# A change to a kernel

A Trainium2 kernel in Tile for eight cores. Each change is traced through the code before it is run; then its result is given, and at the end why.

## The inputs

From the reference program:

~~~python
kernel_name = 'mk_adj_ffn_d1_adj_r2_b35186'
~~~

The reference program's inputs, by name, type and shape, before any split over the cores:

~~~text
x: bfloat16 [10000, 128]
adj: bfloat16 [10000, 10000]
L0_gnn_item_feat: bfloat16 [10000, 128]
L0_gnn_W_item: bfloat16 [128, 128]
L0_gnn_b_item: bfloat16 [128]
L0_gnn_W_user: bfloat16 [128, 128]
L0_gnn_b_user: bfloat16 [128]
L0_ffn_Wg: bfloat16 [128, 8]
L0_ffn_bg: bfloat16 [8]
L0_ffn_bias: bfloat16 [8]
L0_ffn_W1: bfloat16 [8, 128, 256]
L0_ffn_b1: bfloat16 [8, 256]
L0_ffn_W2: bfloat16 [8, 256, 128]
L0_ffn_b2: bfloat16 [8, 128]
~~~

## The kernel

This version passes the check below.

~~~python
import concourse.tile as tile
from concourse import mybir, bass
from concourse.expressions import smin, smax
from concourse.masks import make_identity
BF = mybir.dt.bfloat16
F32 = mybir.dt.float32
U32 = mybir.dt.uint32
ACTF = mybir.ActivationFunctionType
ALU = mybir.AluOpType
R = 1264
PRE = 112
QW = 2496
GROUPS = [(0, 128), (112, 512), (624, 512), (1136, 128)]
CHUNKS = [[(0, 20), (20, 19)], [(0, 10), (10, 10), (20, 10), (30, 9)],
          [(0, 10), (10, 10), (20, 10), (30, 9)], [(0, 20), (20, 19)]]
TILE0 = [0, 1, 5, 9]
EPS = 1e-5
def input_shard_spec():
    return {}
def kernel(tc, ins, outs):
    nc = tc.nc
    adj, x, F = ins["adj"], ins["x"], ins["L0_gnn_item_feat"]
    out = outs[0]
    pid = nc.sync.partition_id()
    pid_a = nc.scalar.partition_id()
    row0 = nc.sync.snap(smax(pid * R - PRE, 0), min_val=0, max_val=7 * R - PRE)
    rowN = nc.sync.snap(pid * R, min_val=0, max_val=7 * R)
    f0 = nc.scalar.snap(smin(pid_a * 5, 34), min_val=0, max_val=34)
    from contextlib import ExitStack
    with ExitStack() as es:
        cpool = es.enter_context(tc.sbuf_pool(name="const", bufs=1))
        apool = es.enter_context(tc.sbuf_pool(name="adjp", bufs=3))
        tpool = es.enter_context(tc.sbuf_pool(name="tp", bufs=2))
        wpool = es.enter_context(tc.sbuf_pool(name="work", bufs=2))
        hpool = es.enter_context(tc.sbuf_pool(name="hid", bufs=4))
        ps_g = es.enter_context(tc.psum_pool(name="psg", bufs=2))
        ps_h = es.enter_context(tc.psum_pool(name="psh", bufs=2))
        ps_y = es.enter_context(tc.psum_pool(name="psy", bufs=2))
        ps_m = es.enter_context(tc.psum_pool(name="psm", bufs=2))
        def C(shape, dt, name):
            return cpool.tile(shape, dt, name=name)
        ident = C([128, 128], BF, "ident")
        make_identity(nc, ident[:])
        iota = C([128, 8], F32, "iota")
        for e in range(8):
            nc.gpsimd.memset(iota[:, e:e + 1], float(e))
        mhalf = C([128, 10], F32, "mhalf")
        nc.gpsimd.memset(mhalf[:], -0.5)
        fsh = C([128, 12, 128], BF, "fsh")
        nc.gpsimd.memset(fsh[:, 10:12, :], 0.0)
        w4 = C([128, 2, 128], BF, "w4")
        nc.scalar.dma_start(out=w4[:, 0, :], in_=ins["L0_gnn_W_item"][:, :])
        for a in range(4):
            src = F[bass.ds(f0 * 64 + a * QW, 320), :].rearrange("(j i t) d -> i j (t d)", j=5, t=2)
            nc.scalar.dma_start(out=fsh[32 * a:32 * a + 32, 0:10, :].rearrange("p (j t) d -> p j (t d)", t=2), in_=src)
        nc.scalar.dma_start(out=fsh[96:104, 10:12, :], in_=F[4 * QW:10000, :].rearrange("(i t) d -> i t d", t=2))
        bi = C([128, 128], BF, "bi")
        nc.gpsimd.dma_start(out=bi[:], in_=ins["L0_gnn_b_item"][None, :].broadcast_to([128, 128]))
        xt = C([128, 10, 128], BF, "xt")
        nc.sync.dma_start(out=xt[:, 0, :], in_=x[bass.ds(row0, 128), :])
        nc.sync.dma_start(out=xt[:, 1:10, :], in_=x[bass.ds(rowN, 1152), :].rearrange("(j p) d -> p j d", p=128))
        nc.gpsimd.dma_start(out=w4[:, 1, :], in_=ins["L0_gnn_W_user"][:, :])
        brow = C([17, 128], BF, "brow")
        nc.gpsimd.dma_start(out=brow[0:16, :], in_=ins["L0_ffn_b1"][:, :].rearrange("e (c p) -> (e c) p", c=2))
        nc.gpsimd.dma_start(out=brow[16:17, :], in_=ins["L0_gnn_b_user"][None, :])
        b2 = C([8, 128], BF, "b2")
        nc.gpsimd.dma_start(out=b2[:], in_=ins["L0_ffn_b2"][:, :])
        wg = C([128, 8], BF, "wg")
        nc.gpsimd.dma_start(out=wg[:], in_=ins["L0_ffn_Wg"][:, :])
        gb2 = C([128, 2, 8], BF, "gb2")
        nc.gpsimd.dma_start(out=gb2[:, 0, :], in_=ins["L0_ffn_bg"][None, :].broadcast_to([128, 8]))
        nc.gpsimd.dma_start(out=gb2[:, 1, :], in_=ins["L0_ffn_bias"][None, :].broadcast_to([128, 8]))
        gb = C([128, 8], F32, "gb")
        nc.gpsimd.tensor_add(out=gb[:], in0=gb2[:, 0, :], in1=gb2[:, 1, :])
        zt = C([128, 40, 64], BF, "zt")
        nc.gpsimd.memset(zt[:], 0.0)
        W1 = C([128, 8, 256], BF, "W1")
        W2 = C([128, 16, 128], BF, "W2")
        hall = C([128, 8, 1280], BF, "hall")
        recv = [C([128, 8, n], BF, f"recv{i}") for i, (_, n) in enumerate(GROUPS)]
        WT = C([128, 2, 128], BF, "WT")
        for i in range(2):
            p = ps_m.tile([128, 128], BF, name="tp_ps")
            nc.tensor.transpose(p[:], w4[:, i, :], ident[:])
            nc.scalar.copy(out=WT[:, i, :], in_=p[:])
        fT = C([128, 12, 128], BF, "fT")
        for k in range(3):
            p = ps_m.tile([128, 4, 128], BF, name="tp_ps")
            for q in range(4):
                nc.tensor.transpose(p[:, q, :], fsh[:, 4 * k + q, :], ident[:])
            nc.scalar.copy(out=fT[:, 4 * k:4 * k + 4, :], in_=p[:])
        hsh = C([128, 1280], BF, "hsh")
        h39 = C([128, 2, 128], BF, "h39")
        for k in range(3):
            p = ps_h.tile([128, 4, 128], F32, name="ph")
            for q in range(4):
                nc.tensor.matmul(p[:, q, :], lhsT=fT[:, 4 * k + q, :], rhs=WT[:, 0, :], start=True, stop=True)
            n = 4 if k < 2 else 2
            nc.vector.tensor_tensor(out=hsh[:, 512 * k:512 * k + 128 * n].rearrange("p (s d) -> p s d", d=128),
                                    in0=p[:, 0:n, :], in1=bi[:].unsqueeze(1).broadcast_to([128, n, 128]), op=ALU.add)
            if k == 2:
                nc.vector.tensor_tensor(out=h39[:], in0=p[:, 2:4, :],
                                        in1=bi[:].unsqueeze(1).broadcast_to([128, 2, 128]), op=ALU.add)
        with tc.collective(replica_groups=[list(range(8))], shared_outs=[hall[:]] + [r[:] for r in recv], sems=5) as cc:
            inc = cc.remote_dma_broadcast_einops(hall[:], hsh[:], remote_sem=cc.sems[0], repeat="R p f -> S p R f")
            cc.wait_inc(cc.sems[0], inc, acquire=[hall[:]])
            def hblk(b, t):
                s, j = (b // 5, b % 5) if b < 35 else (7, b - 34)
                return hall[:, s, (j * 2 + t) * 128:(j * 2 + t + 1) * 128]
            def layernorm(src, nt, tag):
                st = wpool.tile([128, nt, 6], F32, name=f"st{tag}")
                mv = wpool.tile([128, nt, 2], F32, name=f"mv{tag}")
                for j in range(nt):
                    nc.vector.bn_stats(out=st[:, j, :], in_=src(j))
                for j in range(nt):
                    nc.vector.bn_aggr(out=mv[:, j, :], in_=st[:, j, :])
                rs = wpool.tile([128, nt, 2], F32, name=f"rs{tag}")
                nc.gpsimd.tensor_scalar(out=mv[:, :, 1:2], in0=mv[:, :, 1:2], scalar1=EPS, scalar2=None, op0=ALU.add)
                nc.gpsimd.tensor_tensor(out=rs[:, :, 0:1], in0=mv[:, :, 1:2], in1=mhalf[:, 0:nt].unsqueeze(2), op=ALU.pow)
                nc.vector.scalar_tensor_tensor(out=rs[:, :, 1:2], in0=mv[:, :, 0:1], scalar=-1.0, in1=rs[:, :, 0:1], op0=ALU.mult, op1=ALU.mult)
                xn = wpool.tile([128, nt, 128], BF, name=f"xn{tag}")
                for j in range(nt):
                    nc.scalar.activation(out=xn[:, j, :], in_=src(j), func=ACTF.Identity, bias=rs[:, j, 1:2], scale=rs[:, j, 0:1])
                return xn
            def transpose_tiles(xn, nt, dst):
                for k in range(0, nt, 4):
                    m = min(4, nt - k)
                    p = ps_m.tile([128, m, 128], BF, name="tp_ps")
                    for q in range(m):
                        nc.tensor.transpose(p[:, q, :], xn[:, k + q, :], ident[:])
                    nc.scalar.copy(out=dst[:, k * 128:(k + m) * 128].rearrange("p (s d) -> p s d", d=128), in_=p[:])
            xnT = C([128, 1280], BF, "xnT")
            xn1 = layernorm(lambda j: xt[:, j, :], 10, "a")
            transpose_tiles(xn1, 10, xnT)
            b1T = C([128, 17], F32, "b1T")
            p = ps_m.tile([128, 17], BF, name="tp_ps")
            nc.tensor.transpose(p[:], brow[:], ident[0:17, 0:17])
            nc.scalar.copy(out=b1T[:], in_=p[:])
            TZ = C([128, 40, 64], BF, "TZ")
            def row(goff):
                return row0 if goff == 0 else rowN + (goff - PRE)
            for g, (goff, U) in enumerate(GROUPS):
                nt, nblk = U // 128, U // 32
                G = ps_g.tile([128, U], F32, name="G")
                nc.tensor.matmul(G[:], lhsT=WT[:, 1, :], rhs=xnT[:, TILE0[g] * 128:TILE0[g] * 128 + U], start=True, stop=False)
                for ci, (b0, nb) in enumerate(CHUNKS[g]):
                    at = apool.tile([128, nblk, nb * 64], BF, name="at")
                    for a in range(4):
                        c0 = a * QW + b0 * 64
                        nc.sync.dma_start(out=at[32 * a:32 * a + 32],
                                          in_=adj[bass.ds(row(goff), U), c0:c0 + nb * 64].rearrange("(n u) j -> u n j", u=32))
                    if g == 0 and ci == 0:
                        nc.sync.dma_start(out=zt[96:128, 0:4, 0:16],
                                          in_=adj[bass.ds(row0, 128), 4 * QW:10000].rearrange("(n u) j -> u n j", u=32))
                        nc.sync.dma_start(out=zt[96:128, 4:40, 0:16],
                                          in_=adj[bass.ds(rowN, 1152), 4 * QW:10000].rearrange("(n u) j -> u n j", u=32))
                        nc.scalar.dma_start(out=W1[:], in_=ins["L0_ffn_W1"][:, :, :].rearrange("e d h -> d e h"))
                        nc.scalar.dma_start(out=W2[:], in_=ins["L0_ffn_W2"][:, :, :].rearrange("e (c p) d -> p (e c) d", p=128))
                    T = tpool.tile([128, nblk, nb, 32, 2], BF, name="T")
                    half = (nb + 1) // 2
                    for s0, s1 in ((0, half), (half, nb)):
                        nc.vector.transpose(T[:, :, s0:s1].rearrange("p n b u t -> p n (b u t)").bitcast(U32),
                                            at[:, :, s0 * 64:s1 * 64].bitcast(U32))
                    for b in range(nb):
                        for t in range(2):
                            nc.tensor.matmul(G[:], lhsT=hblk(b0 + b, t), rhs=T[:, :, b, :, t], start=False, stop=False)
                    if g == 0 and ci == 0:
                        nc.vector.transpose(TZ[:].rearrange("p n j -> p (n j)").bitcast(U32),
                                            zt[:].rearrange("p n j -> p (n j)").bitcast(U32))
                TZv = TZ[:].rearrange("p n (u t) -> p n u t", t=2)
                for t in range(2):
                    nc.tensor.matmul(G[:], lhsT=h39[:, t, :], rhs=TZv[:, TILE0[g] * 4:TILE0[g] * 4 + nblk, :, t], start=False, stop=(t == 1))
                rT = wpool.tile([128, U], BF, name="rT")
                nc.scalar.activation(out=rT[:], in_=G[:], func=ACTF.Relu, bias=b1T[:, 16:17], scale=1.0)
                pr = ps_m.tile([128, nt, 128], BF, name="tp_ps")
                for j in range(nt):
                    nc.tensor.transpose(pr[:, j, :], rT[:, j * 128:(j + 1) * 128], ident[:])
                x1 = wpool.tile([128, nt, 128], F32, name="x1")
                nc.vector.tensor_tensor(out=x1[:], in0=xt[:, TILE0[g]:TILE0[g] + nt, :], in1=pr[:], op=ALU.add)
                xn2 = layernorm(lambda j: x1[:, j, :], nt, "b")
                xT2 = wpool.tile([128, U], BF, name="xT2")
                transpose_tiles(xn2, nt, xT2)
                pl = ps_m.tile([128, nt, 8], F32, name="tp_ps")
                for j in range(nt):
                    nc.tensor.matmul(pl[:, j, :], lhsT=xT2[:, j * 128:(j + 1) * 128], rhs=wg[:], start=True, stop=True)
                L = wpool.tile([128, nt, 8], F32, name="L")
                nc.vector.tensor_tensor(out=L[:], in0=pl[:], in1=gb[:].unsqueeze(1).broadcast_to([128, nt, 8]), op=ALU.add)
                M8 = wpool.tile([128, nt, 8], F32, name="M8")
                I8 = wpool.tile([128, nt, 8], U32, name="I8")
                for j in range(nt):
                    nc.vector.max(out=M8[:, j, :], in_=L[:, j, :])
                    nc.vector.max_index(out=I8[:, j, :], in_max=M8[:, j, :], in_values=L[:, j, :])
                IF = wpool.tile([128, nt, 2], F32, name="IF")
                nc.vector.tensor_copy(out=IF[:], in_=I8[:, :, 0:2])
                ws = wpool.tile([128, nt, 4], F32, name="ws")
                nc.vector.tensor_sub(out=ws[:, :, 0:1], in0=M8[:, :, 1:2], in1=M8[:, :, 0:1])
                nc.scalar.activation(out=ws[:, :, 3:4], in_=ws[:, :, 0:1], func=ACTF.Sigmoid)
                nc.vector.tensor_scalar(out=ws[:, :, 2:3], in0=ws[:, :, 3:4], scalar1=-1.0, scalar2=1.0, op0=ALU.mult, op1=ALU.add)
                cb = wpool.tile([128, 2, nt, 8], F32, name="cb")
                for q in range(2):
                    nc.vector.tensor_tensor(out=cb[:, q], in0=iota[:].unsqueeze(1).broadcast_to([128, nt, 8]),
                                            in1=IF[:, :, q:q + 1].broadcast_to([128, nt, 8]), op=ALU.is_equal)
                    nc.vector.tensor_tensor(out=cb[:, q], in0=cb[:, q], in1=ws[:, :, 2 + q:3 + q].broadcast_to([128, nt, 8]), op=ALU.mult)
                c = wpool.tile([128, nt, 8], F32, name="c")
                nc.vector.tensor_add(out=c[:], in0=cb[:, 0], in1=cb[:, 1])
                cbf = wpool.tile([128, nt, 8], BF, name="cbf")
                nc.vector.tensor_copy(out=cbf[:], in_=c[:])
                pc = ps_m.tile([8, U], BF, name="tp_ps")
                for j in range(nt):
                    nc.tensor.transpose(pc[:, j * 128:(j + 1) * 128], cbf[:, j, :], ident[:])
                cT = wpool.tile([8, U], BF, name="cT")
                nc.scalar.copy(out=cT[:], in_=pc[:])
                pb = ps_m.tile([128, nt, 128], F32, name="tp_ps")
                for j in range(nt):
                    nc.tensor.matmul(pb[:, j, :], lhsT=cT[:, j * 128:(j + 1) * 128], rhs=b2[:], start=True, stop=True)
                nc.vector.tensor_tensor(out=x1[:], in0=x1[:], in1=pb[:], op=ALU.add)
                o = wpool.tile([128, nt, 128], BF, name="o")
                for e in range(8):
                    hs = []
                    for k in range(2):
                        ph = ps_h.tile([128, U], F32, name="ph")
                        nc.tensor.matmul(ph[:], lhsT=W1[:, e, k * 128:(k + 1) * 128], rhs=xT2[:], start=True, stop=True)
                        h = hpool.tile([128, U], BF, name="h")
                        nc.scalar.activation(out=h[:], in_=ph[:], func=ACTF.Relu, bias=b1T[:, 2 * e + k:2 * e + k + 1], scale=1.0)
                        hs.append(h)
                    py = ps_y.tile([128, nt, 128], F32, name="py")
                    for j in range(nt):
                        for k in range(2):
                            nc.tensor.matmul(py[:, j, :], lhsT=hs[k][:, j * 128:(j + 1) * 128], rhs=W2[:, 2 * e + k, :], start=(k == 0), stop=(k == 1))
                    for j in range(nt):
                        nc.vector.scalar_tensor_tensor(out=(o if e == 7 else x1)[:, j, :], in0=py[:, j, :], scalar=c[:, j, e:e + 1],
                                                       in1=x1[:, j, :], op0=ALU.mult, op1=ALU.add)
                inc = cc.remote_dma_broadcast_einops(recv[g][:], o[:].rearrange("p j d -> p (j d)"), remote_sem=cc.sems[1 + g], repeat="R p f -> S p R f")
                cc.wait_inc(cc.sems[1 + g], inc, acquire=[recv[g][:]])
                for r in range(8):
                    if g == 0:
                        if r == 0:
                            continue
                        nc.sync.dma_start(out=out[r * R - PRE:r * R, :], in_=recv[g][0:112, r, :])
                    else:
                        lo = r * R - PRE + goff
                        nc.sync.dma_start(out=out[lo:lo + U, :].rearrange("(j p) d -> p j d", p=128),
                                          in_=recv[g][:, r, :].rearrange("p (j d) -> p j d", d=128))
~~~

## The check

Each version is built for the chip and then run in the instruction-level simulator with its race detector on. The run must end, and the outputs must be finite and agree with the reference within bounds. A version can fail by a data race, a semaphore race, a deadlock, NaN or inf, wrong values, a read of memory that it has not written, or a refusal by the build. The simulator fills memory that was never written with NaN and refuses most reads of bytes that still belong to an earlier tile. Tile gives a tile its slot at its first write; tiles of one tag take their slots in the order in which the code first writes them, while other ready work may be reordered; a deadlock over slots is found when the kernel is built.

## Change 1, to the kernel above

~~~diff
--- before.py
+++ after.py
@@ -1,243 +1,355 @@
+from contextlib import ExitStack
 import concourse.tile as tile
-from concourse import mybir, bass
-from concourse.expressions import smin, smax
-from concourse.masks import make_identity
+from concourse import bass, mybir
+from concourse.expressions import smax
+from concourse.libnrt import CoreAddress, get_dma_mask_from_physical, logical_to_physical_core_id
 BF = mybir.dt.bfloat16
 F32 = mybir.dt.float32
 U32 = mybir.dt.uint32
 ACTF = mybir.ActivationFunctionType
 ALU = mybir.AluOpType
+POOL = mybir.EngineType.Pool
 R = 1264
 PRE = 112
 QW = 2496
-GROUPS = [(0, 128), (112, 512), (624, 512), (1136, 128)]
-CHUNKS = [[(0, 20), (20, 19)], [(0, 10), (10, 10), (20, 10), (30, 9)],
-          [(0, 10), (10, 10), (20, 10), (30, 9)], [(0, 20), (20, 19)]]
-TILE0 = [0, 1, 5, 9]
+Q3 = 8720
+N = 10000
 EPS = 1e-5
+GROUPS = [[0, 1], [2, 3], [4, 5], [6, 7], [8, 9]]
+UNITS = [(0, 10), (10, 10), (20, 10), (30, 10)]
 def input_shard_spec():
     return {}
 def kernel(tc, ins, outs):
+    import numpy as np
     nc = tc.nc
     adj, x, F = ins["adj"], ins["x"], ins["L0_gnn_item_feat"]
     out = outs[0]
     pid = nc.sync.partition_id()
-    pid_a = nc.scalar.partition_id()
-    row0 = nc.sync.snap(smax(pid * R - PRE, 0), min_val=0, max_val=7 * R - PRE)
     rowN = nc.sync.snap(pid * R, min_val=0, max_val=7 * R)
-    f0 = nc.scalar.snap(smin(pid_a * 5, 34), min_val=0, max_val=34)
-    from contextlib import ExitStack
+    rowP = nc.sync.snap(smax(pid * R - PRE, 0), min_val=0, max_val=7 * R - PRE)
     with ExitStack() as es:
         cpool = es.enter_context(tc.sbuf_pool(name="const", bufs=1))
-        apool = es.enter_context(tc.sbuf_pool(name="adjp", bufs=3))
-        tpool = es.enter_context(tc.sbuf_pool(name="tp", bufs=2))
+        apool = es.enter_context(tc.sbuf_pool(name="adjp", bufs=6))
+        tpool = es.enter_context(tc.sbuf_pool(name="tp", bufs=6))
         wpool = es.enter_context(tc.sbuf_pool(name="work", bufs=2))
-        hpool = es.enter_context(tc.sbuf_pool(name="hid", bufs=4))
         ps_g = es.enter_context(tc.psum_pool(name="psg", bufs=2))
         ps_h = es.enter_context(tc.psum_pool(name="psh", bufs=2))
         ps_y = es.enter_context(tc.psum_pool(name="psy", bufs=2))
         ps_m = es.enter_context(tc.psum_pool(name="psm", bufs=2))
         def C(shape, dt, name):
             return cpool.tile(shape, dt, name=name)
+        id_d = nc.inline_tensor(np.eye(128, dtype=mybir.dt.np(BF)), name="ident_d")
+        io_d = nc.inline_tensor(np.tile(np.arange(8, dtype=np.float32), (128, 1)), name="iota_d")
         ident = C([128, 128], BF, "ident")
-        make_identity(nc, ident[:])
         iota = C([128, 8], F32, "iota")
-        for e in range(8):
-            nc.gpsimd.memset(iota[:, e:e + 1], float(e))
+        xt = C([128, 10, 128], BF, "xt")
+        w2 = C([128, 2, 128], BF, "w2")
+        ft = C([128, 40, 260], BF, "ft")
+        bi = C([128, 128], BF, "bi")
+        bu = C([1, 128], BF, "bu")
+        ones = C([1, 128], BF, "ones")
+        zer = C([1, 130], BF, "zer")
+        brow = C([16, 128], BF, "brow")
+        b2 = C([8, 128], BF, "b2")
+        wg = C([128, 8], BF, "wg")
+        gb2 = C([128, 2, 8], BF, "gb2")
+        gb = C([128, 8], F32, "gb")
+        W1 = C([128, 8, 256], BF, "W1")
+        W2 = C([128, 16, 128], BF, "W2")
         mhalf = C([128, 10], F32, "mhalf")
         nc.gpsimd.memset(mhalf[:], -0.5)
-        fsh = C([128, 12, 128], BF, "fsh")
-        nc.gpsimd.memset(fsh[:, 10:12, :], 0.0)
-        w4 = C([128, 2, 128], BF, "w4")
-        nc.scalar.dma_start(out=w4[:, 0, :], in_=ins["L0_gnn_W_item"][:, :])
-        for a in range(4):
-            src = F[bass.ds(f0 * 64 + a * QW, 320), :].rearrange("(j i t) d -> i j (t d)", j=5, t=2)
-            nc.scalar.dma_start(out=fsh[32 * a:32 * a + 32, 0:10, :].rearrange("p (j t) d -> p j (t d)", t=2), in_=src)
-        nc.scalar.dma_start(out=fsh[96:104, 10:12, :], in_=F[4 * QW:10000, :].rearrange("(i t) d -> i t d", t=2))
-        bi = C([128, 128], BF, "bi")
+        nc.vector.memset(ft[:, :, 0:2], 1.0)
+        nc.vector.memset(ft[:, :, 258:260], 1.0)
+        nc.vector.memset(ones[:], 1.0)
+        nc.vector.memset(zer[:], 0.0)
+        recv = [C([128, 7, len(g) * 128], BF, f"recv{i}") for i, g in enumerate(GROUPS)]
+        def urows(t):
+            if t < 8:
+                return (rowN + (t // 2) * 256 + t % 2, 2, 128)
+            return (rowN + 1024, 1, 128) if t == 8 else (rowP, 1, PRE)
+        nc.scalar.dma_start(out=ident[:], in_=id_d[:, :])
+        nc.scalar.dma_start(out=w2[:, 0, :], in_=ins["L0_gnn_W_item"][:, :])
+        nc.scalar.dma_start(out=w2[:, 1, :], in_=ins["L0_gnn_W_user"][:, :])
+        def load_f(q):
+            b0, nb = UNITS[q]
+            for a in range(4):
+                n = 9 if (q == 3 and a < 3) else nb
+                c0 = a * QW + b0 * 64 if (a < 3 or b0 < 20) else Q3 + (b0 - 20) * 64
+                nc.scalar.dma_start(out=ft[32 * a:32 * a + 32, b0:b0 + n, 2:258],
+                                    in_=F[c0:c0 + n * 64, :].rearrange("(b i t) d -> i b (t d)", i=32, t=2))
+            if b0 == 20:
+                nc.gpsimd.memset(ft[96:120, 20, :], 0.0)
+        chunks = {}
+        def load_chunk(t, c):
+            at = apool.tile([128, 4, 1280], BF, name="at")
+            r0, step, cnt = urows(t)
+            if cnt < 128:
+                nc.gpsimd.memset(at[:, 3, :].bitcast(U32), 0)
+            for a in range(4):
+                n = 1216 if (c == 1 and a < 3) else 1280
+                c0 = a * QW + c * 1280 if (a < 3 or c == 0) else Q3
+                if t < 9:
+                    src = adj[bass.ds(r0, 128, step=step) if step > 1 else bass.ds(r0, 128), c0:c0 + n]
+                    nc.sync.dma_start(out=at[32 * a:32 * a + 32, :, 0:n], in_=src.rearrange("(n u) j -> u n j", u=32))
+                else:
+                    src = adj[bass.ds(r0, 96), c0:c0 + n]
+                    nc.sync.dma_start(out=at[32 * a:32 * a + 32, 0:3, 0:n], in_=src.rearrange("(n u) j -> u n j", u=32))
+                    nc.sync.dma_start(out=at[32 * a:32 * a + 16, 3, 0:n], in_=adj[bass.ds(r0 + 96, 16), c0:c0 + n])
+            chunks[t, c] = at
+        load_f(0)
+        for k in range(4):
+            nc.sync.dma_start(out=xt[:, 2 * k:2 * k + 2, :], in_=x[bass.ds(rowN + 256 * k, 256), :].rearrange("(p j) d -> p j d", j=2))
+        load_chunk(0, 0)
+        load_f(1)
+        nc.sync.dma_start(out=xt[:, 8, :], in_=x[bass.ds(rowN + 1024, 128), :])
+        nc.vector.memset(xt[96:128, 9, :], 0.0)
+        nc.sync.dma_start(out=xt[0:PRE, 9, :], in_=x[bass.ds(rowP, PRE), :])
+        load_chunk(0, 1)
+        load_f(2)
+        load_f(3)
         nc.gpsimd.dma_start(out=bi[:], in_=ins["L0_gnn_b_item"][None, :].broadcast_to([128, 128]))
-        xt = C([128, 10, 128], BF, "xt")
-        nc.sync.dma_start(out=xt[:, 0, :], in_=x[bass.ds(row0, 128), :])
-        nc.sync.dma_start(out=xt[:, 1:10, :], in_=x[bass.ds(rowN, 1152), :].rearrange("(j p) d -> p j d", p=128))
-        nc.gpsimd.dma_start(out=w4[:, 1, :], in_=ins["L0_gnn_W_user"][:, :])
-        brow = C([17, 128], BF, "brow")
-        nc.gpsimd.dma_start(out=brow[0:16, :], in_=ins["L0_ffn_b1"][:, :].rearrange("e (c p) -> (e c) p", c=2))
-        nc.gpsimd.dma_start(out=brow[16:17, :], in_=ins["L0_gnn_b_user"][None, :])
-        b2 = C([8, 128], BF, "b2")
-        nc.gpsimd.dma_start(out=b2[:], in_=ins["L0_ffn_b2"][:, :])
-        wg = C([128, 8], BF, "wg")
+        nc.gpsimd.dma_start(out=bu[:], in_=ins["L0_gnn_b_user"][None, :])
         nc.gpsimd.dma_start(out=wg[:], in_=ins["L0_ffn_Wg"][:, :])
-        gb2 = C([128, 2, 8], BF, "gb2")
         nc.gpsimd.dma_start(out=gb2[:, 0, :], in_=ins["L0_ffn_bg"][None, :].broadcast_to([128, 8]))
         nc.gpsimd.dma_start(out=gb2[:, 1, :], in_=ins["L0_ffn_bias"][None, :].broadcast_to([128, 8]))
-        gb = C([128, 8], F32, "gb")
-        nc.gpsimd.tensor_add(out=gb[:], in0=gb2[:, 0, :], in1=gb2[:, 1, :])
-        zt = C([128, 40, 64], BF, "zt")
-        nc.gpsimd.memset(zt[:], 0.0)
-        W1 = C([128, 8, 256], BF, "W1")
-        W2 = C([128, 16, 128], BF, "W2")
-        hall = C([128, 8, 1280], BF, "hall")
-        recv = [C([128, 8, n], BF, f"recv{i}") for i, (_, n) in enumerate(GROUPS)]
+        nc.gpsimd.dma_start(out=iota[:], in_=io_d[:, :])
+        nc.gpsimd.dma_start(out=brow[:], in_=ins["L0_ffn_b1"][:, :].rearrange("e (c p) -> (e c) p", c=2))
+        nc.gpsimd.dma_start(out=b2[:], in_=ins["L0_ffn_b2"][:, :])
         WT = C([128, 2, 128], BF, "WT")
+        p = ps_m.tile([128, 2, 128], BF, name="m_ps")
         for i in range(2):
-            p = ps_m.tile([128, 128], BF, name="tp_ps")
-            nc.tensor.transpose(p[:], w4[:, i, :], ident[:])
-            nc.scalar.copy(out=WT[:, i, :], in_=p[:])
-        fT = C([128, 12, 128], BF, "fT")
-        for k in range(3):
-            p = ps_m.tile([128, 4, 128], BF, name="tp_ps")
-            for q in range(4):
-                nc.tensor.transpose(p[:, q, :], fsh[:, 4 * k + q, :], ident[:])
-            nc.scalar.copy(out=fT[:, 4 * k:4 * k + 4, :], in_=p[:])
-        hsh = C([128, 1280], BF, "hsh")
-        h39 = C([128, 2, 128], BF, "h39")
-        for k in range(3):
-            p = ps_h.tile([128, 4, 128], F32, name="ph")
-            for q in range(4):
-                nc.tensor.matmul(p[:, q, :], lhsT=fT[:, 4 * k + q, :], rhs=WT[:, 0, :], start=True, stop=True)
-            n = 4 if k < 2 else 2
-            nc.vector.tensor_tensor(out=hsh[:, 512 * k:512 * k + 128 * n].rearrange("p (s d) -> p s d", d=128),
-                                    in0=p[:, 0:n, :], in1=bi[:].unsqueeze(1).broadcast_to([128, n, 128]), op=ALU.add)
-            if k == 2:
-                nc.vector.tensor_tensor(out=h39[:], in0=p[:, 2:4, :],
-                                        in1=bi[:].unsqueeze(1).broadcast_to([128, 2, 128]), op=ALU.add)
-        with tc.collective(replica_groups=[list(range(8))], shared_outs=[hall[:]] + [r[:] for r in recv], sems=5) as cc:
-            inc = cc.remote_dma_broadcast_einops(hall[:], hsh[:], remote_sem=cc.sems[0], repeat="R p f -> S p R f")
-            cc.wait_inc(cc.sems[0], inc, acquire=[hall[:]])
-            def hblk(b, t):
-                s, j = (b // 5, b % 5) if b < 35 else (7, b - 34)
-                return hall[:, s, (j * 2 + t) * 128:(j * 2 + t + 1) * 128]
-            def layernorm(src, nt, tag):
-                st = wpool.tile([128, nt, 6], F32, name=f"st{tag}")
-                mv = wpool.tile([128, nt, 2], F32, name=f"mv{tag}")
-                for j in range(nt):
-                    nc.vector.bn_stats(out=st[:, j, :], in_=src(j))
-                for j in range(nt):
-                    nc.vector.bn_aggr(out=mv[:, j, :], in_=st[:, j, :])
-                rs = wpool.tile([128, nt, 2], F32, name=f"rs{tag}")
-                nc.gpsimd.tensor_scalar(out=mv[:, :, 1:2], in0=mv[:, :, 1:2], scalar1=EPS, scalar2=None, op0=ALU.add)
-                nc.gpsimd.tensor_tensor(out=rs[:, :, 0:1], in0=mv[:, :, 1:2], in1=mhalf[:, 0:nt].unsqueeze(2), op=ALU.pow)
-                nc.vector.scalar_tensor_tensor(out=rs[:, :, 1:2], in0=mv[:, :, 0:1], scalar=-1.0, in1=rs[:, :, 0:1], op0=ALU.mult, op1=ALU.mult)
-                xn = wpool.tile([128, nt, 128], BF, name=f"xn{tag}")
-                for j in range(nt):
-                    nc.scalar.activation(out=xn[:, j, :], in_=src(j), func=ACTF.Identity, bias=rs[:, j, 1:2], scale=rs[:, j, 0:1])
-                return xn
-            def transpose_tiles(xn, nt, dst):
-                for k in range(0, nt, 4):
-                    m = min(4, nt - k)
-                    p = ps_m.tile([128, m, 128], BF, name="tp_ps")
-                    for q in range(m):
-                        nc.tensor.transpose(p[:, q, :], xn[:, k + q, :], ident[:])
-                    nc.scalar.copy(out=dst[:, k * 128:(k + m) * 128].rearrange("p (s d) -> p s d", d=128), in_=p[:])
-            xnT = C([128, 1280], BF, "xnT")
-            xn1 = layernorm(lambda j: xt[:, j, :], 10, "a")
-            transpose_tiles(xn1, 10, xnT)
-            b1T = C([128, 17], F32, "b1T")
-            p = ps_m.tile([128, 17], BF, name="tp_ps")
-            nc.tensor.transpose(p[:], brow[:], ident[0:17, 0:17])
-            nc.scalar.copy(out=b1T[:], in_=p[:])
-            TZ = C([128, 40, 64], BF, "TZ")
-            def row(goff):
-                return row0 if goff == 0 else rowN + (goff - PRE)
-            for g, (goff, U) in enumerate(GROUPS):
-                nt, nblk = U // 128, U // 32
-                G = ps_g.tile([128, U], F32, name="G")
-                nc.tensor.matmul(G[:], lhsT=WT[:, 1, :], rhs=xnT[:, TILE0[g] * 128:TILE0[g] * 128 + U], start=True, stop=False)
-                for ci, (b0, nb) in enumerate(CHUNKS[g]):
-                    at = apool.tile([128, nblk, nb * 64], BF, name="at")
-                    for a in range(4):
-                        c0 = a * QW + b0 * 64
-                        nc.sync.dma_start(out=at[32 * a:32 * a + 32],
-                                          in_=adj[bass.ds(row(goff), U), c0:c0 + nb * 64].rearrange("(n u) j -> u n j", u=32))
-                    if g == 0 and ci == 0:
-                        nc.sync.dma_start(out=zt[96:128, 0:4, 0:16],
-                                          in_=adj[bass.ds(row0, 128), 4 * QW:10000].rearrange("(n u) j -> u n j", u=32))
-                        nc.sync.dma_start(out=zt[96:128, 4:40, 0:16],
-                                          in_=adj[bass.ds(rowN, 1152), 4 * QW:10000].rearrange("(n u) j -> u n j", u=32))
-                        nc.scalar.dma_start(out=W1[:], in_=ins["L0_ffn_W1"][:, :, :].rearrange("e d h -> d e h"))
-                        nc.scalar.dma_start(out=W2[:], in_=ins["L0_ffn_W2"][:, :, :].rearrange("e (c p) d -> p (e c) d", p=128))
-                    T = tpool.tile([128, nblk, nb, 32, 2], BF, name="T")
-                    half = (nb + 1) // 2
-                    for s0, s1 in ((0, half), (half, nb)):
-                        nc.vector.transpose(T[:, :, s0:s1].rearrange("p n b u t -> p n (b u t)").bitcast(U32),
-                                            at[:, :, s0 * 64:s1 * 64].bitcast(U32))
-                    for b in range(nb):
-                        for t in range(2):
-                            nc.tensor.matmul(G[:], lhsT=hblk(b0 + b, t), rhs=T[:, :, b, :, t], start=False, stop=False)
-                    if g == 0 and ci == 0:
-                        nc.vector.transpose(TZ[:].rearrange("p n j -> p (n j)").bitcast(U32),
-                                            zt[:].rearrange("p n j -> p (n j)").bitcast(U32))
-                TZv = TZ[:].rearrange("p n (u t) -> p n u t", t=2)
-                for t in range(2):
-                    nc.tensor.matmul(G[:], lhsT=h39[:, t, :], rhs=TZv[:, TILE0[g] * 4:TILE0[g] * 4 + nblk, :, t], start=False, stop=(t == 1))
-                rT = wpool.tile([128, U], BF, name="rT")
-                nc.scalar.activation(out=rT[:], in_=G[:], func=ACTF.Relu, bias=b1T[:, 16:17], scale=1.0)
-                pr = ps_m.tile([128, nt, 128], BF, name="tp_ps")
-                for j in range(nt):
-                    nc.tensor.transpose(pr[:, j, :], rT[:, j * 128:(j + 1) * 128], ident[:])
-                x1 = wpool.tile([128, nt, 128], F32, name="x1")
-                nc.vector.tensor_tensor(out=x1[:], in0=xt[:, TILE0[g]:TILE0[g] + nt, :], in1=pr[:], op=ALU.add)
-                xn2 = layernorm(lambda j: x1[:, j, :], nt, "b")
-                xT2 = wpool.tile([128, U], BF, name="xT2")
-                transpose_tiles(xn2, nt, xT2)
-                pl = ps_m.tile([128, nt, 8], F32, name="tp_ps")
-                for j in range(nt):
-                    nc.tensor.matmul(pl[:, j, :], lhsT=xT2[:, j * 128:(j + 1) * 128], rhs=wg[:], start=True, stop=True)
-                L = wpool.tile([128, nt, 8], F32, name="L")
-                nc.vector.tensor_tensor(out=L[:], in0=pl[:], in1=gb[:].unsqueeze(1).broadcast_to([128, nt, 8]), op=ALU.add)
-                M8 = wpool.tile([128, nt, 8], F32, name="M8")
-                I8 = wpool.tile([128, nt, 8], U32, name="I8")
-                for j in range(nt):
-                    nc.vector.max(out=M8[:, j, :], in_=L[:, j, :])
-                    nc.vector.max_index(out=I8[:, j, :], in_max=M8[:, j, :], in_values=L[:, j, :])
-                IF = wpool.tile([128, nt, 2], F32, name="IF")
+            nc.tensor.transpose(p[:, i, :], w2[:, i, :], ident[:])
+        nc.scalar.copy(out=WT[:], in_=p[:])
+        b1T = C([128, 16], F32, "b1T")
+        xnT = C([128, 10, 128], BF, "xnT")
+        def norm_stats(src, js, tag):
+            nt = len(js)
+            st = wpool.tile([128, nt, 6], F32, name=f"st{tag}")
+            mv = wpool.tile([128, nt, 2], F32, name=f"mv{tag}")
+            for i, j in enumerate(js):
+                nc.vector.bn_stats(out=st[:, i, :], in_=src(j))
+            for i in range(nt):
+                nc.vector.bn_aggr(out=mv[:, i, :], in_=st[:, i, :])
+            rs = wpool.tile([128, nt, 2], F32, name=f"rs{tag}")
+            nc.gpsimd.tensor_scalar(out=mv[:, :, 1:2], in0=mv[:, :, 1:2], scalar1=EPS, scalar2=None, op0=ALU.add)
+            nc.gpsimd.tensor_tensor(out=rs[:, :, 0:1], in0=mv[:, :, 1:2], in1=mhalf[:, 0:nt].unsqueeze(2), op=ALU.pow)
+            nc.vector.scalar_tensor_tensor(out=rs[:, :, 1:2], in0=mv[:, :, 0:1], scalar=-1.0, in1=rs[:, :, 0:1], op0=ALU.mult, op1=ALU.mult)
+            return rs
+        def normalise(src, js, rs, tag):
+            xn = wpool.tile([128, len(js), 128], BF, name=f"xn{tag}")
+            for i, j in enumerate(js):
+                nc.scalar.activation(out=xn[:, i, :], in_=src(j), func=ACTF.Identity, bias=rs[:, i, 1:2], scale=rs[:, i, 0:1])
+            return xn
+        def transpose_tiles(xn, n, dst):
+            p = ps_m.tile([128, n, 128], BF, name="m_ps")
+            for q in range(n):
+                nc.tensor.transpose(p[:, q, :], xn[:, q, :], ident[:])
+            nc.scalar.copy(out=dst, in_=p[:])
+        def ln1_stages():
+            st = []
+            for js in ([0, 1, 2, 3], [4, 5, 6, 7], [8, 9]):
+                d = {}
+                def a(js=js, d=d):
+                    d["rs"] = norm_stats(lambda j: xt[:, j, :], js, "a")
+                    d["xn"] = normalise(lambda j: xt[:, j, :], js, d["rs"], "a")
+                def b(js=js, d=d):
+                    transpose_tiles(d["xn"], len(js), xnT[:, js[0]:js[-1] + 1, :])
+                st += [a, b]
+            def c():
+                p = ps_m.tile([128, 16], BF, name="m_ps")
+                nc.tensor.transpose(p[:], brow[:], ident[0:16, 0:16])
+                nc.scalar.copy(out=b1T[:], in_=p[:])
+                nc.vector.tensor_add(out=gb[:], in0=gb2[:, 0, :], in1=gb2[:, 1, :])
+            return st + [c]
+        cc = es.enter_context(tc.collective(replica_groups=[list(range(8))], shared_outs=[r[:] for r in recv], sems=5))
+        Ts = {}
+        def transposes(t, q):
+            at = chunks[t, q // 2]
+            T = tpool.tile([128, 10, 4, 64], BF, name="T")
+            s = (q % 2) * 640
+            nb = 9 if q == 3 else 10
+            nc.vector.transpose(T[:, 0:nb].rearrange("p b n u -> p n b u").bitcast(U32),
+                                at[:, :, s:s + nb * 64].rearrange("p n (b u) -> p n b u", u=64).bitcast(U32))
+            if q == 3:
+                nc.vector.transpose(T[96:128, 9].bitcast(U32), at[96:128, :, 1216:1280].bitcast(U32))
+            Ts[t, q] = T
+        Gs = {}
+        def matmuls(t, q):
+            T = Ts[t, q]
+            if q == 0:
+                Gs[t] = ps_g.tile([128, 130], F32, name="G")
+                nc.tensor.matmul(Gs[t][:], lhsT=zer[:, 0:128], rhs=zer[:], start=True, stop=False)
+            G = Gs[t]
+            for b in range(10):
+                p0 = 96 if (q == 3 and b == 9) else 0
+                v = T[p0:128, b].rearrange("p n (u t) -> p (n u) t", t=2)
+                last = q == 3 and b == 9
+                nc.tensor.matmul(G[:, 0:129], lhsT=v[:, :, 0], rhs=ft[p0:128, 10 * q + b, 1:130], start=False, stop=False)
+                nc.tensor.matmul(G[:, 1:130], lhsT=v[:, :, 1], rhs=ft[p0:128, 10 * q + b, 130:259], start=False, stop=last)
+        gsum = {}
+        def drain(t):
+            gt = wpool.tile([128, 128], BF, name=f"gt{t % 2}")
+            nc.scalar.copy(out=gt[:], in_=Gs[t][:, 1:129])
+            s = wpool.tile([128, 2], F32, name=f"s{t % 2}")
+            nc.vector.tensor_copy(out=s[:], in_=Gs[t][:, 0:130:129])
+            nc.gpsimd.tensor_add(out=s[:, 0:1], in0=s[:, 0:1], in1=s[:, 1:2])
+            gsum[t] = (gt, s)
+        def post_stages(g, final):
+            js = GROUPS[g]
+            nt = len(js)
+            U = nt * 128
+            d = {}
+            W = wpool.tile
+            def p1():
+                p = ps_m.tile([128, nt, 128], BF, name="m_ps")
+                for i, t in enumerate(js):
+                    nc.tensor.transpose(p[:, i, :], gsum[t][0][:], ident[:])
+                d["gT"] = W([128, nt, 128], BF, name="gT")
+                nc.scalar.copy(out=d["gT"][:], in_=p[:])
+            def p2():
+                p = ps_m.tile([128, nt, 128], F32, name="m_ps")
+                z = W([128, nt, 128], F32, name="z")
+                d["x1"] = W([128, nt, 128], F32, name="x1")
+                for i, t in enumerate(js):
+                    nc.tensor.matmul(p[:, i, :], lhsT=xnT[:, t, :], rhs=WT[:, 1, :], start=True, stop=False)
+                    nc.tensor.matmul(p[:, i, :], lhsT=ones[:], rhs=bu[:], start=False, stop=False)
+                    nc.tensor.matmul(p[:, i, :], lhsT=d["gT"][:, i, :], rhs=WT[:, 0, :], start=False, stop=True)
+                for i, t in enumerate(js):
+                    nc.vector.scalar_tensor_tensor(out=z[:, i, :], in0=bi[:], scalar=gsum[t][1][:, 0:1], in1=p[:, i, :], op0=ALU.mult, op1=ALU.add)
+                nc.vector.scalar_tensor_tensor(out=d["x1"][:], in0=z[:], scalar=0.0, in1=xt[:, js[0]:js[-1] + 1, :], op0=ALU.max, op1=ALU.add)
+            def p3():
+                src = lambda i: d["x1"][:, i, :]
+                rs = norm_stats(src, list(range(nt)), "b")
+                d["xn2"] = normalise(src, list(range(nt)), rs, "b")
+            def p4():
+                d["xT2"] = W([128, nt, 128], BF, name="xT2")
+                transpose_tiles(d["xn2"], nt, d["xT2"][:])
+            def p5():
+                p = ps_m.tile([128, nt, 8], F32, name="m_ps")
+                for i in range(nt):
+                    nc.tensor.matmul(p[:, i, :], lhsT=d["xT2"][:, i, :], rhs=wg[:], start=True, stop=True)
+                L = W([128, nt, 8], F32, name="L")
+                nc.vector.tensor_tensor(out=L[:], in0=p[:], in1=gb[:].unsqueeze(1).broadcast_to([128, nt, 8]), op=ALU.add)
+                M8 = d["M8"] = W([128, nt, 8], F32, name="M8")
+                I8 = d["I8"] = W([128, nt, 8], U32, name="I8")
+                for i in range(nt):
+                    nc.vector.max(out=M8[:, i, :], in_=L[:, i, :])
+                    nc.vector.max_index(out=I8[:, i, :], in_max=M8[:, i, :], in_values=L[:, i, :])
+            def p6():
+                M8, I8 = d["M8"], d["I8"]
+                ev = nc.vector if final else nc.gpsimd
+                ws = W([128, nt, 4], F32, name="ws")
+                ev.tensor_sub(out=ws[:, :, 0:1], in0=M8[:, :, 1:2], in1=M8[:, :, 0:1])
+                nc.scalar.activation(out=ws[:, :, 3:4], in_=ws[:, :, 0:1], func=ACTF.Sigmoid)
+                nc.scalar.activation(out=ws[:, :, 2:3], in_=ws[:, :, 0:1], func=ACTF.Sigmoid, scale=-1.0)
+                IF = W([128, nt, 2], F32, name="IF")
                 nc.vector.tensor_copy(out=IF[:], in_=I8[:, :, 0:2])
-                ws = wpool.tile([128, nt, 4], F32, name="ws")
-                nc.vector.tensor_sub(out=ws[:, :, 0:1], in0=M8[:, :, 1:2], in1=M8[:, :, 0:1])
-                nc.scalar.activation(out=ws[:, :, 3:4], in_=ws[:, :, 0:1], func=ACTF.Sigmoid)
-                nc.vector.tensor_scalar(out=ws[:, :, 2:3], in0=ws[:, :, 3:4], scalar1=-1.0, scalar2=1.0, op0=ALU.mult, op1=ALU.add)
-                cb = wpool.tile([128, 2, nt, 8], F32, name="cb")
-                for q in range(2):
-                    nc.vector.tensor_tensor(out=cb[:, q], in0=iota[:].unsqueeze(1).broadcast_to([128, nt, 8]),
-                                            in1=IF[:, :, q:q + 1].broadcast_to([128, nt, 8]), op=ALU.is_equal)
-                    nc.vector.tensor_tensor(out=cb[:, q], in0=cb[:, q], in1=ws[:, :, 2 + q:3 + q].broadcast_to([128, nt, 8]), op=ALU.mult)
-                c = wpool.tile([128, nt, 8], F32, name="c")
-                nc.vector.tensor_add(out=c[:], in0=cb[:, 0], in1=cb[:, 1])
-                cbf = wpool.tile([128, nt, 8], BF, name="cbf")
-                nc.vector.tensor_copy(out=cbf[:], in_=c[:])
-                pc = ps_m.tile([8, U], BF, name="tp_ps")
-                for j in range(nt):
-                    nc.tensor.transpose(pc[:, j * 128:(j + 1) * 128], cbf[:, j, :], ident[:])
-                cT = wpool.tile([8, U], BF, name="cT")
-                nc.scalar.copy(out=cT[:], in_=pc[:])
-                pb = ps_m.tile([128, nt, 128], F32, name="tp_ps")
-                for j in range(nt):
-                    nc.tensor.matmul(pb[:, j, :], lhsT=cT[:, j * 128:(j + 1) * 128], rhs=b2[:], start=True, stop=True)
-                nc.vector.tensor_tensor(out=x1[:], in0=x1[:], in1=pb[:], op=ALU.add)
-                o = wpool.tile([128, nt, 128], BF, name="o")
-                for e in range(8):
-                    hs = []
-                    for k in range(2):
-                        ph = ps_h.tile([128, U], F32, name="ph")
-                        nc.tensor.matmul(ph[:], lhsT=W1[:, e, k * 128:(k + 1) * 128], rhs=xT2[:], start=True, stop=True)
-                        h = hpool.tile([128, U], BF, name="h")
-                        nc.scalar.activation(out=h[:], in_=ph[:], func=ACTF.Relu, bias=b1T[:, 2 * e + k:2 * e + k + 1], scale=1.0)
-                        hs.append(h)
-                    py = ps_y.tile([128, nt, 128], F32, name="py")
-                    for j in range(nt):
+                cb = W([128, 2, nt, 8], F32, name="cb")
+                nc.vector.tensor_tensor(out=cb[:], in0=iota[:].unsqueeze(1).unsqueeze(1).broadcast_to([128, 2, nt, 8]),
+                                        in1=IF[:].rearrange("p n q -> p q n").unsqueeze(3).broadcast_to([128, 2, nt, 8]), op=ALU.is_equal)
+                ev.tensor_tensor(out=cb[:], in0=cb[:], in1=ws[:, :, 2:4].rearrange("p n q -> p q n").unsqueeze(3).broadcast_to([128, 2, nt, 8]), op=ALU.mult)
+                c = d["c"] = W([128, nt, 8], F32, name="c")
+                ev.tensor_add(out=c[:], in0=cb[:, 0], in1=cb[:, 1])
+                d["cbf"] = W([128, nt, 8], BF, name="cbf")
+                ev.tensor_copy(out=d["cbf"][:], in_=c[:])
+            def p7():
+                p = ps_m.tile([8, nt, 128], BF, name="m_ps")
+                for i in range(nt):
+                    nc.tensor.transpose(p[:, i, :], d["cbf"][:, i, :], ident[:])
+                d["cT"] = W([8, nt, 128], BF, name="cT")
+                nc.scalar.copy(out=d["cT"][:], in_=p[:])
+            def p8():
+                p = ps_m.tile([128, nt, 128], F32, name="m_ps")
+                for i in range(nt):
+                    nc.tensor.matmul(p[:, i, :], lhsT=d["cT"][:, i, :], rhs=b2[:], start=True, stop=True)
+                nc.vector.tensor_tensor(out=d["x1"][:], in0=d["x1"][:], in1=p[:], op=ALU.add)
+                if not final:
+                    d["ys"] = W([128, 8, nt, 128], BF, name="ys")
+                d["o"] = W([128, nt, 128], BF, name="o")
+            def ex(e):
+                def run():
+                    if e < 8:
+                        ph = ps_h.tile([128, 2, U], F32, name="ph")
+                        h = W([128, 2, U], BF, name="h")
                         for k in range(2):
-                            nc.tensor.matmul(py[:, j, :], lhsT=hs[k][:, j * 128:(j + 1) * 128], rhs=W2[:, 2 * e + k, :], start=(k == 0), stop=(k == 1))
-                    for j in range(nt):
-                        nc.vector.scalar_tensor_tensor(out=(o if e == 7 else x1)[:, j, :], in0=py[:, j, :], scalar=c[:, j, e:e + 1],
-                                                       in1=x1[:, j, :], op0=ALU.mult, op1=ALU.add)
-                inc = cc.remote_dma_broadcast_einops(recv[g][:], o[:].rearrange("p j d -> p (j d)"), remote_sem=cc.sems[1 + g], repeat="R p f -> S p R f")
-                cc.wait_inc(cc.sems[1 + g], inc, acquire=[recv[g][:]])
-                for r in range(8):
-                    if g == 0:
-                        if r == 0:
-                            continue
-                        nc.sync.dma_start(out=out[r * R - PRE:r * R, :], in_=recv[g][0:112, r, :])
+                            nc.tensor.matmul(ph[:, k, :], lhsT=W1[:, e, 128 * k:128 * k + 128], rhs=d["xT2"][:].rearrange("p j u -> p (j u)"), start=True, stop=True)
+                        for k in range(2):
+                            nc.scalar.activation(out=h[:, k, :], in_=ph[:, k, :], func=ACTF.Relu, bias=b1T[:, 2 * e + k:2 * e + k + 1], scale=1.0)
+                        d["h", e] = h
+                    if e > 0:
+                        f = e - 1
+                        h = d["h", f]
+                        py = ps_y.tile([128, nt, 128], F32, name="py")
+                        for i in range(nt):
+                            for k in range(2):
+                                nc.tensor.matmul(py[:, i, :], lhsT=h[:, k, 128 * i:128 * i + 128], rhs=W2[:, 2 * f + k, :], start=(k == 0), stop=(k == 1))
+                        for i in range(nt):
+                            c = d["c"][:, i, f:f + 1]
+                            if final:
+                                nc.vector.scalar_tensor_tensor(out=(d["o"] if f == 7 else d["x1"])[:, i, :], in0=py[:, i, :], scalar=c,
+                                                               in1=d["x1"][:, i, :], op0=ALU.mult, op1=ALU.add)
+                            else:
+                                nc.scalar.activation(out=d["ys"][:, f, i, :], in_=py[:, i, :], func=ACTF.Copy, scale=c)
+                return run
+            def fin():
+                if not final:
+                    ys = d["ys"]
+                    for w in (4, 2, 1):
+                        nc.gpsimd.tensor_add(out=ys[:, 0:w], in0=ys[:, 0:w], in1=ys[:, w:2 * w])
+                    nc.gpsimd.tensor_add(out=d["o"][:], in0=d["x1"][:], in1=ys[:, 0])
+            def send():
+                o = d["o"]
+                for arm in tc.SwitchCoreId([POOL], n=128):
+                    r = arm.logical % 8
+                    home = arm.logical - r
+                    tgt = logical_to_physical_core_id(home, arm.node_id_4)
+                    if r:
+                        peer = CoreAddress.from_physical(tgt)
+                        mask = get_dma_mask_from_physical(arm.pa.phys, tgt)
+                        cc.remote_dma(recv[g][:, r - 1, :], o[:].rearrange("p j d -> p (j d)"), remote_sem=cc.sems[g],
+                                      pid=peer.pnc, routing_id=peer.rid, dma_engine_mask=mask)
                     else:
-                        lo = r * R - PRE + goff
-                        nc.sync.dma_start(out=out[lo:lo + U, :].rearrange("(j p) d -> p j d", p=128),
-                                          in_=recv[g][:, r, :].rearrange("p (j d) -> p j d", d=128))
+                        if g == 0:
+                            cc.wait_entry_barrier(synchronizes=[recv[0][:]])
+                        total = 0
+                        for s in range(1, 8):
+                            sp = logical_to_physical_core_id(home + s, arm.node_id_4)
+                            total += bin(get_dma_mask_from_physical(sp, tgt)).count("1")
+                        cc.wait_inc(cc.sems[g], total, acquire=[recv[g][:]])
+                        for s in range(8):
+                            src = o if s == 0 else recv[g][:, s - 1, :].rearrange("p (j d) -> p j d", d=128)
+                            b = s * R
+                            if g < 4:
+                                nc.gpsimd.dma_start(out=out[b + 256 * g:b + 256 * g + 256, :].rearrange("(p j) d -> p j d", j=2), in_=src)
+                            else:
+                                nc.gpsimd.dma_start(out=out[b + 1024:b + 1152, :], in_=src[:, 0, :])
+                                if s:
+                                    nc.gpsimd.dma_start(out=out[b - PRE:b, :], in_=src[0:PRE, 1, :])
+            return [p1, p2, p3, p4, p5, p6, p7, p8] + [ex(e) for e in range(9)] + [fin, send]
+        units = [(t, q) for g in GROUPS for t in g for q in range(4)]
+        pending = ln1_stages()
+        left = 4
+        transposes(*units[0])
+        loads = [(t, c) for g in GROUPS for t in g for c in range(2)][2:]
+        for u, (t, q) in enumerate(units):
+            if u % 2 == 0 and loads:
+                load_chunk(*loads.pop(0))
+            if u == 4:
+                nc.scalar.dma_start(out=W1[:], in_=ins["L0_ffn_W1"][:, :, :].rearrange("e d h -> d e h"))
+                nc.scalar.dma_start(out=W2[:], in_=ins["L0_ffn_W2"][:, :, :].rearrange("e (c p) d -> p (e c) d", p=128))
+            if u + 1 < len(units):
+                transposes(*units[u + 1])
+            matmuls(t, q)
+            n = -(-len(pending) // left) if left > 0 else len(pending)
+            for _ in range(n):
+                pending.pop(0)()
+            left -= 1
+            if q == 3:
+                drain(t)
+                g = next(i for i, js in enumerate(GROUPS) if t in js)
+                if t == GROUPS[g][-1]:
+                    assert not pending
+                    pending = post_stages(g, g == len(GROUPS) - 1)
+                    left = 7
+        for s in pending:
+            s()
~~~

### Trace

1. Hunks in order.
 - Header and constants: `GROUPS` is now five pairs of 128-row tiles. `UNITS` is four spans of ten column blocks, and `Q3 = 8720`.
 - Pools: `adjp` and `tp` get 6 slots, `hid` goes, PSUM keeps four pools of 2. `ident` and `iota` come from inline DRAM tensors.
 - Items: the sharded projection, `hall`, `hsh`, `h39` and `zt` go. Every core loads all of F into `ft` [128,40,260].
 - Adjacency: `load_chunk` fills `at` [128,4,1280], and `transposes` writes `T` [128,10,4,64].
 - Accumulation: `G` [128,130] has users on partitions, opened by a zero matmul. `drain` copies it out.
 - Tail: stages `p1`..`p8`, nine `ex`, `fin`, `send`. The broadcast becomes a gather to core 0 through `SwitchCoreId`, with `sems=5`.

2. Column coverage. Quarter a<3: chunk 0 takes a*2496..+1280 and chunk 1 takes 1216 more, 2496 in all. Quarter 3: chunk 0 is 7488..8768 and chunk 1 is 8720..10000. Are columns 8720..8767 counted twice? Block 20 of quarter 3 starts at 8720, and partition 96+i holds items 8720+2i and +1, so the 48 repeated items sit on i=0..23. `nc.gpsimd.memset(ft[96:120, 20, :], 0.0)` zeroes those rows, ones columns included. It is written after the `load_f(2)` loads of the same bytes, so Tile orders it. The repeat contributes zero.

3. `ft` loads. q=3, a<3: n=9 from a*2496+1920, ending at +2496. q=3, a=3: Q3+640..10000. Unloaded: `ft[0:96, 39, 2:258]`. Is it read? For q=3, b=9, `p0 = 96`, so only partitions 96..127 are read. The bytes stay unread.

4. Transposes. `nb = 9` at q=3 reads `at` columns 640..1216, written for every quarter. The second call reads `at[96:128, :, 1216:1280]`, written where a=3 (n=1280). `T[0:96, 9]` stays unwritten and the matmul skips it through `p0`. Each 32-word block [u, i] goes to `T[32a+i, b, n, u]`, a pair (t) per word. Both views end in 32 contiguous words, three free dims on each side. Start partitions 0 and 96 match on input and output.

5. Tile 9 has 112 rows. The memset covers `at[:, 3, :]`, three row blocks come by DMA, then 16 rows go into partitions 32a..32a+15. Users 112..127 get zeros and are finite. `xt[96:128, 9]` is zeroed before the 112-row load. Core 0 computes rows 0..111 there; `if s:` drops that result.

6. Row mapping. For t<8, rows are rowN+256(t//2)+t%2, step 2; `xt` and the output use "(p j) d" with j=2, the same mapping. Largest row: 8848+769+254=9871. Core s covers s*1264..+1152 plus the 112 rows below it: 1152+112=1264, and core 7 ends at 10000. All rows are written once.

7. PSUM arithmetic. t=0 takes `ft` 1:130 (a one, then 128 features) into G 0:129. t=1 takes 130:259 (features, then a one) into G 1:130. So G[:,0]+G[:,129] is the row sum; `0:130:129` picks exactly those. Could the bits be wrong, with two column ranges in one bank? `start=True` on `Gs[t][:]` with [1,128] and [1,130] zeros writes all 130 columns over all quadrants; nothing later uses start in that bank before the drain. Column 0's last write has stop=False, but the Trainium skill's PSUM page says `last_mm` behaves as 0x0. The add is of F32 values.

8. Row tiles. The K=32 pair uses partitions 96..127 for both operands. The skill's TensorE page admits start partitions 0/32/64/96. Both of the pair are in one row tile, and the other accumulating matmuls, apart from the tile's own K=1 opener at partition 0, use all 128 rows; the next tile's K=1 matmul is in the other G slot. Likely there is no collision.

9. Algebra in `p2`. xn·Wu + bu + (adj·F)·Wi, then `bi * rowsum` added, max 0, plus x. This equals projecting first and adding the bias per item. Is rounding adj·F to bf16 too coarse? It is one relative rounding per element before a 128-term product, while the earlier version rounded h; similar size. The bound itself is not printed. One PSUM input per VectorE call.

10. Gate. ws[3]=sigmoid(M1-M0), ws[2]=sigmoid(-(M1-M0)), matching 1 minus the former. `cb` uses three free dims [2,nt,8]. The GpSimd operands `ws`, `cb`, `c`, `ys`, `x1`, `s`, among others, are all SBUF. In `fin`, bf16 halving adds 4, 2, 1; only two experts are nonzero per row, so little is lost.

11. Schedule. ln1: 7 stages, left=4: 2,2,2,1. Post: 19 stages, left=7: 3,3,3,3,3,2,2, empty before the eighth unit, so `assert not pending` holds. Slots: at u=0 chunk 2 is loaded, at u=2 chunk 3, at u=36 none remain; at most three live in six. `T`: unit u+1 is written ahead of unit u's matmuls, two live in six. `h`: ex(2) needs h0's slot, whose readers ran in ex(1). `p1` of group 0 is emitted before t=2's drain. No slot cycle.

12. Space. PSUM: G 520 B, ph 2*256*4=2048 B, py and m_ps at most 1024 B, each a bank, 8 banks. SBUF: at 61440, T 30720, ft 20800, recv 17920, the rest some tens of KiB; far below 208 KiB.

13. Gather. Peer r writes slot r-1 of core 0's `recv[g]` and raises sems[g]; core 0 waits for the popcount over seven peers, on a semaphore used once per group. Can an early increment satisfy it? Only the full sum meets the count, provided each engine in a mask adds one; `remote_dma`'s own lines are not printed. Core 0 sends no data and instead calls `cc.wait_entry_barrier`; after the entry barrier peers never wait on core 0's Pool stream, so its stall closes no cycle. `recv` has one slot per group and is not reused. `o` alternates two slots and its readers are traced.

14. Remaining legality. For s==0, `src = o` hands the tile itself to `in_` where other calls slice it; whether `dma_start` accepts it is not in the printed lines. `ACTF.Copy` with an AP scale: the skill's ScalarE page allows a [128,1] pointer scale on ACTIVATE. `bass.ds(..., step=step)` and `nc.inline_tensor` are likewise unseen.

15. Weighing. No printed line yields an unwritten read, lost order, or slot cycle. The riskiest new access is the ragged block 39, closed by `p0 = 96 if (q == 3 and b == 9) else 0`; next is the repeated 48 columns, closed by the `ft[96:120, 20, :]` memset. Residual doubt lies with the hand-written gather and the unsliced tile. The forecast is a pass.

Verdict before the run: it passes the check (chance of passing: 72 in 100).

### Result

The version passed the check.

## Why change 1 passed

A near version read memory that it had not written, or went out of bounds:

~~~text
concourse.bass_interp.WorkerFailure: Worker process crashed during simulation: 2 (exit code 1), 3 (exit code 1), 4 (exit code 1), 5 (exit code 1), 6 (exit code 1), 7 (exit code 1), 8 (exit code 1)
Worker 2 raised RuntimeError: Attempt to read data for sbuf tensor at_2446 (id: 191) accessed memory that's potentially conflicting with
- at_1373 (line 84, id: 136)
(The other workers' errors are in this exception's `raised`, and on stderr.)
~~~

From that version to this one:

~~~diff
--- before.py
+++ after.py
@@ -84,4 +84,6 @@
             at = apool.tile([128, 4, 1280], BF, name="at")
             r0, step, cnt = urows(t)
+            if cnt < 128:
+                nc.gpsimd.memset(at[:, 3, :].bitcast(U32), 0)
             for a in range(4):
                 n = 1216 if (c == 1 and a < 3) else 1280
~~~

The place most likely to break is tile 9, the only one with `cnt` below 128. Its loads write `at[32 * a:32 * a + 32, 0:3, 0:n]` and `at[32 * a:32 * a + 16, 3, 0:n]`. Without more, 16 partitions of each quarter in block 3 (64 in all, users 112 to 127) have no writer. The transposes still read all of `at[:, :, s:s + nb * 64]`.

The near version lacks exactly `nc.gpsimd.memset(at[:, 3, :].bitcast(U32), 0)` under `if cnt < 128:`. Its run reports a read of `at_2446` conflicting with `at_1373`. The message names no instruction. The added line runs for tile 9 alone and only `transposes` reads an `at` tile, so the reader is tile 9's transpose. `at_1373` is an earlier tenant of the slot, since twenty `at` tiles share `bufs=6`.

The deciding rule comes from the stated check and the message: the simulator refuses most reads of bytes still belonging to an earlier tile. The memset covers all 128 partitions and 1280 columns of block 3 before the loads overwrite the 16-row parts, and Tile orders these overlapping writes. Blocks 0 to 2 are filled by the 96-row load over the columns that are read.

Core 0 stores no tile 9 row of its own and only `src[0:PRE, 1, :]` of each peer's, so the 16 rows are dropped. What stale bytes would do on a chip was not run.

The trace in hindsight. Step 5 decided it: the memset covers `at[:, 3, :]` before the 16-row loads. It did not mention the slot's earlier tenant.

Step 6 is false at "Largest row: 8848+769+254=9871": that is tile 7; tile 8 reaches 8848+1024+127=9999, still in bounds.

Steps 13 and 14 rested on unseen lines. The pass settles that the build accepts `src = o`, the stepped `bass.ds` and `nc.inline_tensor`, and that the simulator finds no race in the gather. In step 13, `cc.wait_inc` itself holds no engine; the later reads of `recv[g]` wait. Step 9's rounding stayed within the check's bound.

To carry over. When a change gives one tile fewer rows than the full-tile reader consumes, list the partitions and blocks its loads leave unwritten, and look for a write covering them in that same tile, because a rotated slot still holds an earlier tile's bytes.
